# A change to a kernel

A Trainium2 kernel in raw Bass. Each change is traced through the code before it is run; then its result is given, and at the end why.

## The inputs

From the reference program:

~~~python
kernel_name = 'mk_gps_d2_gnn_r16_dc8b11'
~~~

The reference program's inputs, by name, type and shape:

~~~text
x: float32 [6250, 256]
src: int32 [106250]
dst: int32 [106250]
edge_attr_4: float32 [106250, 4]
edge_attr_8: float32 [106250, 8]
node_vec1: float32 [6250, 1]
L0_gnn_W: float32 [256, 256]
L0_gnn_att_src: float32 [4, 64]
L0_gnn_att_dst: float32 [4, 64]
L0_gnn_bias: float32 [256]
L0_mix_w_qkv: float32 [256, 768]
L0_mix_b_qkv: float32 [768]
L0_mix_kln_g: float32 [32]
L0_mix_kln_b: float32 [32]
L0_mix_vln_g: float32 [32]
L0_mix_vln_b: float32 [32]
L0_mix_w1: float32 [256, 256]
L0_mix_b1: float32 [256]
L0_mix_w2: float32 [256, 256]
L0_mix_b2: float32 [256]
L0_ffn_Wr: float32 [256, 8]
L0_ffn_br: float32 [8]
L0_ffn_W1: float32 [8, 256, 512]
L0_ffn_b1: float32 [8, 512]
L0_ffn_W2: float32 [8, 512, 256]
L0_ffn_b2: float32 [8, 256]
L0_ffn_gamma: float32 [256]
L0_ffn_beta: float32 [256]
L1_gnn_sc_w0: float32 [64, 64]
L1_gnn_sc_w1: float32 [64, 64]
L1_gnn_lin1_w0: float32 [64, 64]
L1_gnn_lin1_w1: float32 [64, 64]
L1_gnn_fc_w1: float32 [8, 64]
L1_gnn_fc_w2: float32 [64, 256]
L1_gnn_lin2_w00: float32 [64, 64]
L1_gnn_lin2_w01: float32 [64, 64]
L1_gnn_lin2_w10: float32 [64, 64]
L1_gnn_lin2_w11: float32 [64, 64]
L1_mix_Wqkv: float32 [1536, 256]
L1_mix_Wout: float32 [256, 512]
L1_mix_bout: float32 [256]
L1_ffn_attention_mask: float32 [8, 1, 1, 256]
L1_ffn_wr: float32 [256, 1]
L1_ffn_br: float32 [1]
L1_ffn_w1: float32 [256, 1024]
L1_ffn_b1: float32 [1024]
L1_ffn_w2: float32 [1024, 256]
L1_ffn_b2: float32 [256]
~~~

## The kernel

This version passes the check below. Parts that the changes do not touch are left out, as marked.

~~~python
from contextlib import ExitStack, contextmanager
import concourse.bass as bass
from concourse import mybir
F32 = mybir.dt.float32
I32 = mybir.dt.int32
BF16 = mybir.dt.bfloat16
U32 = mybir.dt.uint32
U16 = mybir.dt.uint16
ALU = mybir.AluOpType
ACT = mybir.ActivationFunctionType
AX = mybir.AxisListType
N = 6250
C = 256
R = 125
TILES = N // R
CH = 2 * R
CHUNKS = N // CH
E = 106250
P = 128
GT = 5
GE = P * GT
FULL = E // GE
GROUPS = FULL + 1
TAIL = (E - FULL * GE) // GT
ETILES = GROUPS * GT
SLOTS = 6
AHEAD = 3
W = 64
NPAD = N + W
# ... lines 30 to 40 left out
INV_SQRT3 = 3.0 ** -0.5
# ... lines 42 to 54 left out
def hold(eng, sem, value):
    eng.wait_ge(sem, value)
    eng.nop(nofuse=True)
# ... lines 58 to 70 left out
        last = nc.vector.tensor_scalar(xn[:, t, :], x[:, t, :], rn[:, t, 0:1], rn[:, t, 1:2], ALU.mult, ALU.add)
    return last
def front0(env):
    nc, a, sem, ident, ones, stats = (env[k] for k in ("nc", "a", "sem", "ident", "ones", "stats"))
# ... lines 75 to 80 left out
    with ExitStack() as ctx:
        sb = lambda n, s, d=F32: ctx.enter_context(nc.sbuf_tensor("f0_" + n, s, d))
        pb = lambda n, s: ctx.enter_context(nc.psum_tensor("f0_" + n, s, F32))
# ... lines 84 to 117 left out
        s_w = sem("f0_weights")
# ... lines 119 to 124 left out
        s_T = sem("f0_transposed")
        s_xnT = sem("f0_xnT")
        s_h = sem("f0_h")
# ... lines 128 to 134 left out
        s_acc = sem("f0_accumulated")
# ... lines 136 to 178 left out
        with nc.Block() as block:
# ... lines 180 to 297 left out
            def _(pe):
# ... lines 299 to 325 left out
                def sums(u, s):
                    for t in range(2):
                        i = 2 * u + t
                        pe.wait_ge(s_kvn, i + 1)
                        for g in range(2):
                            nc.tensor.matmul(pS[:, 129 * g:129 * g + 129], kvn[:, t, 258 + 128 * g:386 + 128 * g],
                                             kvn[:, t, 129 * g:129 * g + 129], start=False, stop=False,
                                             skip_group_check=True)
# ... lines 334 to 343 left out
                nc.tensor.matmul(pS[:, 0:258], env["zeros"][0:1, 0:128], env["zeros"][0:1, 0:258], start=True, stop=False,
                                 skip_group_check=True)
                nc.tensor.matmul(pK[:, 0:2], env["zeros"][0:1, 0:128], env["zeros"][0:1, 0:2], start=True, stop=False,
                                 skip_group_check=True)
# ... lines 348 to 372 left out
        with nc.Block() as block:
# ... lines 374 to 384 left out
            def _(pe):
# ... lines 386 to 413 left out
                nc.tensor.transpose(pT[0:8, 1, 0:R], amax[:, :], ident[0:R, 0:R]).then_inc(s_f["amT"], 1)
                pe.wait_ge(s_f["am1"], 1)
                nc.tensor.transpose(pT[0:1, 1, 128:136], am1[:, :], ident[0:8, 0:8]).then_inc(s_f["amr"], 1)
# ... lines 417 to 510 left out
def edge_indices(env):
    nc, a, sem, ident = (env[k] for k in ("nc", "a", "sem", "ident"))
    srcI, dstRel, baseF, spanI = (env[k] for k in ("srcI", "dstRel", "baseF", "spanI"))
    with ExitStack() as ctx:
        sb = lambda n, s, d=F32: ctx.enter_context(nc.sbuf_tensor("ei_" + n, s, d))
# ... lines 516 to 524 left out
        sp_ = sb("sp", [1, GROUPS])
# ... lines 526 to 530 left out
        with nc.Block() as block:
            @block.sync
            def _(sp):
# ... lines 534 to 539 left out
                for i in range(2):
                    sp.dma_start(gd[i, 0:FULL].rearrange("(b q o) -> q b o", q=QB, o=1), gm[:, :, i:i + 1])\
                      .then_inc(s_st, 16)
                    sp.dma_start(gd[i:i + 1, FULL:GROUPS], gmt[:, i:i + 1]).then_inc(s_st, 16)
                sp.wait_ge(s_st, 64)
                sp.dma_start(grow[:, :, :], gd.rearrange("(o i) g -> o i g", o=1)).then_inc(s_row, 16)
                sp.dma_start(gB[:, :], gd[0:1, :].broadcast_to([P, GROUPS])).then_inc(s_row, 16)
                sp.wait_ge(s_row, 32)
            @block.vector
            def _(v):
# ... lines 550 to 570 left out
                nc.vector.tensor_copy(baseF[:, :], grow[:, 0, :])
                nc.vector.tensor_tensor(out=sp_[:, :], in0=grow[:, 1, :], in1=grow[:, 0, :], op=ALU.subtract)
                v.drain()
                nc.vector.tensor_reduce(spanI[:, :], sp_[:, :], AX.X, ALU.max)
                nc.vector.tensor_tensor(out=dstRel[:, :].rearrange("p (g j) -> p g j", j=GT),
                                        in0=dstT[:, :].rearrange("p (g j) -> p g j", j=GT),
                                        in1=gB[:, :].unsqueeze(2).broadcast_to([P, GROUPS, GT]), op=ALU.subtract)
                v.drain()
            @block.tensor
            def _(pe):
                for i in range(2):
                    pe.wait_ge(s_mm if i == 0 else s_cv, 1)
                    for b in range(NB):
                        for j in range(GT):
                            last = nc.tensor.transpose(pt[:, NB * i + b, QB * j:QB * (j + 1)],
# ... lines 586 to 594 stand in the diff
        def _(pool):
            nc.gpsimd.iota(iotaI[:, :], pattern=[[1, W]], base=0, channel_multiplier=0).then_inc(s_i, 1)
        @block.vector
        def _(v):
            for t in zero:
# ... lines 600 to 606 stand in the diff
        one_pass()
# ... lines 608 to 614 stand in the diff
            def _(pool):
                m = len(dma_sems)
# ... lines 617 to 625 stand in the diff
    srcI, baseI = env["srcI"], env["baseI"]
    with ExitStack() as ctx:
        sb = lambda n, s, d=F32: ctx.enter_context(nc.sbuf_tensor("e0_" + n, s, d))
        pb = lambda n, s: ctx.enter_context(nc.psum_tensor("e0_" + n, s, F32))
        ix = sb("ix", [P, SLOTS, GT], I32)
        rows = sb("rows", [P, SLOTS, GT, TAB0])
        dw = sb("dw", [W, SLOTS, 24], BF16)
        oh = sb("oh", [P, SLOTS, GT, W])
        ohT = sb("ohT", [W, 2, GT, P], BF16)
        lg = sb("lg", [P, GT, 8])
        ee = sb("ee", [P, 4, GT, H0])
        msg = sb("msg", [P, 3, GT, TAB0])
        us = sb("us", [128, 2, TAB0])
        eye2 = sb("eye2", [128, W])
        pT = pb("pT", [W, 1024])
        pE = pb("pE", [P, 2, 512])
        pU = pb("pU", [128, 2, 512])
        pF = pb("pF", [128, 2, 512])
        s_gat = env["s_rows"]
        s_dw = [sem(f"e0_dw{i}") for i in range(SLOTS)]
        s_ix, s_oh, s_T, s_ohT, s_E, s_lg, s_ed, s_p, s_msg, s_acc, s_us, s_flip, s_add = (
            sem("e0_" + n) for n in ("ix", "oh", "T", "ohT", "E", "logits", "exponents", "p", "msg", "acc", "copied",
                                     "flip", "added"))
        with nc.Block() as block:
            @block.vector
            def _(v):
                nc.vector.tensor_tensor(out=eye2[:, :], in0=ident[:, 0:W], in1=ident[:, W:2 * W], op=ALU.add)
                v.drain()
        def one_pass():
            with nc.Block() as block:
                @block.gpsimd
                def _(pool):
                    def step(g, s, lo, hi):
                        hold(pool, s_ix, g + 1)
                        for j in range(GT):
                            nc.gpsimd.indirect_dma_start(
                                out=rows[:, s, j, :], out_offset=None, in_=env["tab0"],
                                in_offset=bass.IndirectOffsetOnAxis(ap=ix[:, s, j:j + 1], axis=0))\
                              .then_inc(s_gat[s], 16)
                    sweep(pool, GROUPS, step, SLOTS, AHEAD)
                @block.sync
                def _(sp):
                    def step(g, s, lo, hi):
# ... lines 669 to 671 left out
                        sp.dma_start(dw[:, s, :], env["dst_tab"][bass.ds(base, W), :]).then_inc(s_dw[s], 16)
                    sweep(sp, GROUPS, step, SLOTS, AHEAD)
                @block.scalar
                def _(act):
                    def stage(g, s, lo):
                        if lo >= SLOTS:
                            hold(act, s_msg, g - SLOTS + 1)
                        nc.scalar.copy(ix[:, s, :], srcI[:, bass.ds(g * GT, GT)]).then_inc(s_ix, 1)
# ... lines 680 to 686 left out
                    def copied(g, s, lo):
                        if lo >= 2:
                            hold(act, s_flip, g - 1)
                        hold(act, s_acc, g + 1)
                        nc.scalar.copy(us[:, s % 2, :], pU[:, s % 2, 0:TAB0]).then_inc(s_us, 1)
                    def step(g, s, lo, hi):
# ... lines 693 to 697 left out
                        if hi <= GROUPS - 3:
                            turn(g + 2, (s + 2) % SLOTS, lo + 2)
                        if lo >= 3:
                            hold(act, s_acc, g - 2)
                        hold(act, s_ed, g + 1)
                        nc.scalar.activation(msg[:, s % 3, :, C:TAB0], ee[:, 2 + s % 2, :, :], ACT.Exp).then_inc(s_p, 1)
                        if lo >= 2:
                            copied(g - 2, s, lo - 2)
                        if hi <= GROUPS - 4:
                            stage(g + 3, (s + 3) % SLOTS, lo + 3)
                        if lo == GROUPS - 1:
                            copied(g - 1, s + 1, lo)
                            copied(g, s, lo)
                    sweep(act, GROUPS, step, SLOTS, AHEAD)
                @block.vector
                def _(v):
# ... lines 714 to 720 stand in the diff
                        w = acc[:, :, bass.ds(base, W)]
                        nc.vector.tensor_tensor(out=w, in0=w,
                                                in1=pF[:, s % 2, 0:2 * W].rearrange("p (k n) -> p k n", k=2), op=ALU.add)
                        w = den[:, bass.ds(base, W)]
                        nc.vector.tensor_tensor(out=w, in0=w, in1=pF[0:H0, s % 2, 2 * W:3 * W], op=ALU.add).then_inc(s_add, 1)
                    def exponents(g, s, lo):
                        v.wait_ge(s_gat[s], (g // SLOTS + 1) * 16 * GT)
                        if lo >= 1:
                            v.wait_ge(s_ed, g)
# ... lines 730 to 734 left out
                        nc.vector.tensor_tensor(out=ee[:, 0, :, :], in0=rows[:, s, :, C:C + H0], in1=lg[:, :, 0:H0],
# ... lines 736 to 747 left out
                    def messages(g, s, lo):
                        v.wait_ge(s_p, g + 1)
                        nc.vector.tensor_tensor(
# ... lines 751 to 753 left out
                          .then_inc(s_msg, 1)
# ... lines 755 to 773 left out
                def _(pe):
                    def turn(g, s, lo):
# ... lines 776 to 780 left out
                        last.then_inc(s_T, 1)
# ... lines 782 to 790 left out
                    def sums(g, s, lo):
                        pe.wait_ge(s_msg, g + 1)
                        if lo >= 2:
                            pe.wait_ge(s_us, g - 1)
# ... lines 795 to 798 left out
                        last.then_inc(s_acc, 1)
                    def flip(g, s, lo):
                        pe.wait_ge(s_us, g + 1)
                        if lo >= 2:
                            pe.wait_ge(s_add, g - 1)
                        for k in range(2):
                            nc.tensor.matmul(pF[:, s % 2, k * W:k * W + W], us[:, s % 2, 128 * k:128 * k + 128],
                                             eye2[:, :], start=True, stop=True)
                        nc.tensor.matmul(pF[0:H0, s % 2, 2 * W:3 * W], us[:, s % 2, C:TAB0], eye2[:, :],
                                         start=True, stop=True).then_inc(s_flip, 1)
                    def step(g, s, lo, hi):
# ... lines 810 to 813 left out
                        if hi <= GROUPS - 3:
# ... lines 815 to 817 left out
                        if lo >= 3:
                            flip(g - 3, s + 1, lo - 3)
                        if hi <= GROUPS - 2:
                            logits(g + 1, (s + 1) % SLOTS, lo + 1)
                        if lo == GROUPS - 1:
                            sums(g - 1, (s - 1) % SLOTS, lo - 1)
                            flip(g - 2, s, lo)
                            sums(g, s, lo)
# ... lines 826 to 832 stand in the diff
def back0(env, acc, den):
    nc, a, sem, ident, ones, stats = (env[k] for k in ("nc", "a", "sem", "ident", "ones", "stats"))
    cv = env["chunk_view"]
    g0, g0b, pself = env["g0"], env["g0b"], env["pself"]
    x_v, tab_v, x1_v = cv(env["x_in"]), cv(env["tab0"]), cv(env["x_d"][0])
    with ExitStack() as ctx:
        sb = lambda n, s, d=F32: ctx.enter_context(nc.sbuf_tensor("b0_" + n, s, d))
        pb = lambda n, s: ctx.enter_context(nc.psum_tensor("b0_" + n, s, F32))
# ... lines 841 to 845 left out
        us = sb("us", [128, 2, 2, CH])
        ds_ = sb("ds", [H0, 2, CH])
# ... lines 848 to 859 left out
        pU, pN, pH, pO, pT = (pb("pU", [R, 2, 512]), pb("pN", [R, 512]), pb("pH", [128, 512]), pb("pO", [R, 2, 512]),
                              pb("pT", [128, 512]))
        pSum = pb("pSum", [128, 512])
        s_w, s_z = sem("b0_weights"), sem("b0_consts")
# ... lines 864 to 866 left out
        s_us, s_U, s_H, s_g, s_O, s_x1, s_var, s_rstd, s_rn, s_xn1, s_T, s_xT, s_dn, s_rd, s_sum, s_sc, s_xx = (
            sem("b0_" + n) for n in ("sums", "U", "H", "gelu", "O", "x1", "var", "rstd", "scales", "xn1", "T", "xT", "den",
# ... lines 869 to 888 left out
        with nc.Block() as block:
            @block.sync
            def _(sp):
                def load(u, s):
                    rows_dma(sp, xt[:, s, :, :], x_v[u], s_ld[s])
                    rows_dma(sp, ht[:, s, :, :], tab_v[u], s_ld[s])
                    sp.dma_start(xnT[:, s, :, :], env["xnT_d"][0][:, :, bass.ds(u * CH, CH)]).then_inc(s_ld[s], 16)
                def store(u, s):
# ... lines 897 to 899 left out
                    sp.dma_start(env["xnT_d"][1][:, :, bass.ds(u * CH, CH)], xT[:, s, :, :]).then_inc(s_sx[s], 16)
# ... lines 901 to 916 left out
            def _(act):
                def pick(u, s, lo):
# ... lines 919 to 921 left out
                    nc.scalar.copy(ds_[:, s, :], den[:, bass.ds(u * CH, CH)]).then_inc(s_us, 1)
# ... lines 923 to 939 left out
                def turn(u, s, lo):
# ... lines 941 to 943 left out
                    nc.scalar.copy(xT[:, s, :, :], pT[:, 0:2 * CH].rearrange("p (k n) -> p k n", k=2)).then_inc(s_xT, 1)
# ... lines 945 to 974 left out
            def _(v):
                def scales(u, s, lo):
                    if lo >= 2:
                        v.wait_ge(s_xx, u - 1)
                    nc.vector.tensor_copy(sc[:, s, :, :], sc_all[:, bass.ds(u * 2, 2), :]).then_inc(s_sc, 1)
# ... lines 980 to 985 left out
                def step(u, s, lo, hi):
# ... lines 987 to 992 left out
                    nc.vector.tensor_tensor(out=dn[:, :, :], in0=pN[:, 0:2 * H0].rearrange("p (t h) -> p t h", t=2),
                                            in1=pself[:, bass.ds(u * 2, 2), :], op=ALU.add).then_inc(s_dn, 1)
# ... lines 995 to 1026 left out
            def _(pe):
                def front(u, s, lo):
                    pe.wait_ge(s_us, u + 1)
# ... lines 1030 to 1082 left out
                nc.tensor.matmul(pSum[:, 0:2], env["zeros"][0:1, 0:128], env["zeros"][0:1, 0:2], start=True, stop=False,
                                 skip_group_check=True)
# ... lines 1085 to 1091 left out
def ffn0(env):
    nc, a, sem, ident, ones, stats = (env[k] for k in ("nc", "a", "sem", "ident", "ones", "stats"))
# ... lines 1094 to 1096 left out
    with ExitStack() as ctx:
        sb = lambda n, s, d=F32: ctx.enter_context(nc.sbuf_tensor("m_" + n, s, d))
        pb = lambda n, s: ctx.enter_context(nc.psum_tensor("m_" + n, s, F32))
# ... lines 1100 to 1123 left out
        s_w, s_l, s_act, s_l2, s_e, s_wb = (sem("m_" + n) for n in ("weights", "logits", "exp", "l2", "experts", "wB"))
# ... lines 1125 to 1127 left out
        s_H, s_g, s_O, s_Or, s_x2, s_var, s_rstd, s_xn2, s_T, s_xT = (
            sem("m_" + n) for n in ("H", "gelu", "O", "Oread", "x2", "var", "rstd", "xn2", "T", "xT"))
        with nc.Block() as block:
            @block.sync
            def _(sp):
# ... lines 1133 to 1138 left out
                for j in range(2):
                    e = sp.value_load(ei[0:1, j:j + 1], min_val=0, max_val=E8 - 1)
                    ix = bass.ds(e, 1)
# ... lines 1142 to 1354 left out
def front1(env):
    nc, a, sem, ident, ones = (env[k] for k in ("nc", "a", "sem", "ident", "ones"))
# ... lines 1357 to 1360 left out
    with ExitStack() as ctx:
        sb = lambda n, s, d=F32: ctx.enter_context(nc.sbuf_tensor("f1_" + n, s, d))
# ... lines 1363 to 1380 left out
        pb = lambda n, s: ctx.enter_context(nc.psum_tensor("f1_" + n, s, F32))
        pA, pKV, pY, pS = pb("pA", [128, 2, 512]), pb("pKV", [128, 4, 512]), pb("pY", [R, 512]), pb("pS", [128, 512])
        s_w, s_kvw, s_c, s_t, s_tc, s_m = (sem("f1_" + n) for n in ("weights", "kvweights", "consts", "T", "Tc", "mask"))
        s_ld = [sem("f1_load0"), sem("f1_load1")]
        s_st = [sem("f1_store0"), sem("f1_store1")]
        s_kv, s_sq, s_ss, s_sd, s_kvn, s_acc, s_Y, s_row = (
            sem("f1_" + n) for n in ("kv", "sq", "ss", "sd", "kvn", "acc", "Y", "rows"))
# ... lines 1388 to 1444 left out
        with nc.Block() as block:
            @block.sync
            def _(sp):
# ... lines 1448 to 1450 left out
                def step(u, s, lo, hi):
                    if lo >= 2:
                        sp.wait_ge(s_kv, (u - 1) * 4)
                    sp.dma_start(xnT[:, s, :, :], env["xnT_d"][2][:, :, bass.ds(u * CH, CH)]).then_inc(s_ld[s], 16)
# ... lines 1455 to 1462 left out
            def _(pe):
                def sums(u, t):
                    i = u * 2 + t
                    pe.wait_ge(s_kvn, 2 * i + 2)
                    for g in range(4):
                        last = nc.tensor.matmul(pS[:, 128 * g:128 * g + 128], kvn[:, t, HID + 128 * g:HID + 128 * g + 128],
                                                kvn[:, t, 128 * g:128 * g + 128], start=False, stop=False,
                                                skip_group_check=True)
                    last.then_inc(s_acc, 1)
# ... lines 1472 to 1494 left out
                nc.tensor.matmul(pS[:, :], env["zeros"][0:1, 0:128], env["zeros"][0:1, :], start=True, stop=False,
                                 skip_group_check=True)
# ... lines 1497 to 1521 left out
            def _(v):
                def normalize(u, h, lo):
# ... lines 1524 to 1527 left out
                    if lo >= 1:
                        v.wait_ge(s_acc, u * 2 + t - 1)
                    nc.vector.tensor_tensor(
                        out=kvn[:, t, HID * b:HID * b + HID].rearrange("p (h d) -> p h d", d=64),
                        in0=pKV[0:R, h, :].rearrange("p (h d) -> p h d", d=64),
                        in1=ri[:, b, :].unsqueeze(2).broadcast_to([R, 8, 64]), op=ALU.mult).then_inc(s_kvn, 1)
# ... lines 1534 to 1571 left out
def vector_rows():
    runs = []
    for c in range(3):
        for k in range(2):
            us = [u for u in range(64) if (64 + 3 * u + c) // 128 == k]
            runs.append((k, (64 + 3 * us[0] + c) % 128, c, us[0], len(us)))
    return runs
def edges1(env, z):
    nc, a, sem, ident = (env[k] for k in ("nc", "a", "sem", "ident"))
    srcI, baseI = env["srcI"], env["baseI"]
    PAIRS = (GT + 1) // 2
    with ExitStack() as ctx:
        sb = lambda n, s, d=F32: ctx.enter_context(nc.sbuf_tensor("e1_" + n, s, d))
        pb = lambda n, s: ctx.enter_context(nc.psum_tensor("e1_" + n, s, F32))
        ix = sb("ix", [P, SLOTS, GT], I32)
        rows = sb("rows", [P, 3, GT, C])
        es = sb("es", [P, SLOTS, GT, 8])
        ea = sb("ea", [P, SLOTS, GT, 4])
        esT = sb("esT", [8 * GT, 2, P])
# ... lines 1591 to 1608 stand in the diff
            @block.gpsimd
            def _(pool):
                nc.gpsimd.memset(w1[:, :, :], 0.0)
                nc.gpsimd.memset(w2[:, :, :], 0.0)
                for t in (env["b1_sc"], env["b1_lin2"]):
                    nc.gpsimd.memset(t[:, :, :], 0.0)
                pool.drain().then_inc(s_wz, 1)
            @block.sync
            def _(sp):
# ... lines 1618 to 1635 left out
        def one_pass():
            with nc.Block() as block:
                @block.gpsimd
                def _(pool):
                    def step(g, s, lo, hi):
                        hold(pool, s_ix, g + 1)
                        for j in range(GT):
                            nc.gpsimd.indirect_dma_start(
                                out=rows[:, s % 3, j, :], out_offset=None, in_=env["tab1"],
                                in_offset=bass.IndirectOffsetOnAxis(ap=ix[:, s, j:j + 1], axis=0))\
                              .then_inc(s_gat[s], 16)
                    sweep(pool, GROUPS, step, SLOTS, AHEAD)
                @block.sync
                def _(sp):
                    def step(g, s, lo, hi):
                        if lo >= SLOTS:
                            sp.wait_ge(s_T, g - SLOTS + 1)
                            sp.wait_ge(s_oh, g - SLOTS + 1)
                        n, e8, e4 = (TAIL, es_t, ea_t) if lo == GROUPS - 1 else (P, es_v[g], ea_v[g])
                        sp.dma_start(es[0:n, s, :, :].rearrange("p j f -> p (j f)"), e8).then_inc(s_es[s], 16)
                        sp.dma_start(ea[0:n, s, :, :].rearrange("p j f -> p (j f)"), e4).then_inc(s_es[s], 16)
                    sweep(sp, GROUPS, step, SLOTS, AHEAD)
                @block.scalar
                def _(act):
                    def stage(g, s, lo):
                        if lo >= 3:
                            hold(act, s_msg, PAIRS * (g - 2))
                        nc.scalar.copy(ix[:, s, :], srcI[:, bass.ds(g * GT, GT)]).then_inc(s_ix, 1)
                    def front(g, s, lo):
                        if lo >= 2:
                            hold(act, s_F, g - 1)
                        hold(act, s_T, g + 1)
                        nc.scalar.copy(esT[:, s % 2, :], pT).then_inc(s_esT, 1)
                        if lo >= 2:
                            hold(act, s_W, PAIRS * (g - 1))
                        hold(act, s_F, g + 1)
# ... lines 1672 to 1682 stand in the diff
                                stage(i, i, i)
                            front(0, 0, 0)
                        if lo >= 1 and hi <= GROUPS - 3:
# ... lines 1686 to 1738 stand in the diff
                    sweep(v, GROUPS, step, SLOTS, AHEAD)
                @block.tensor
                def _(pe):
                    def front(g, s, lo):
                        if lo >= 1:
                            pe.wait_ge(s_h, g)
                        hold(pe, s_es[s], (g // SLOTS + 1) * 32)
                        nc.tensor.transpose(pT, es[:, s, :, :].rearrange("p j f -> p (j f)"), ident[:, :])\
                          .then_inc(s_T, 1)
                    def first(g, s):
                        hold(pe, s_esT, g + 1)
                        for i in range(PAIRS):
                            last = nc.tensor.matmul(pH[:, P * i:P * (i + 1)], w1[:, i, :], esT[:, s % 2, :],
                                                    start=True, stop=True)
                        last.then_inc(s_F, 1)
                    def second(g, s, lo):
                        pe.wait_ge(s_h, g + 1)
                        for j in range(GT):
                            if lo >= 1 and j % 2 == 0:
                                pe.wait_ge(s_msg, (g - 1) * PAIRS + j // 2 + 1)
                            last = nc.tensor.matmul(pW[:, j // 2, 256 * (j % 2):256 * (j % 2) + 256],
                                                    hT[:, s % 2, j // 2, :], w2[:, j % 2, :], start=True, stop=True)
                            if j % 2 or j == GT - 1:
                                last.then_inc(s_W, 1)
                    def sums(g, s, lo):
# ... lines 1764 to 1789 stand in the diff
                            first(0, 0)
                        if hi <= GROUPS - 2:
                            front(g + 1, (s + 1) % SLOTS, lo + 1)
                        second(g, s, lo)
                        if hi <= GROUPS - 2:
# ... lines 1795 to 1809 stand in the diff
    for r in range(2):
        for i, n in enumerate(("L1_gnn_lin2_w10", "L1_gnn_lin2_w11")):
# ... lines 1812 to 1818 stand in the diff
def back1(env, z):
    nc, a, sem, ident, stats, attr = (env[k] for k in ("nc", "a", "sem", "ident", "stats", "attr"))
    cv = env["chunk_view"]
    x2_v, xn_v, out_v = cv(env["x_d"][1]), cv(env["xn3"]), cv(env["out"])
    wsel = env["wsel"]
    INV2 = 128.0 ** -0.5
    with ExitStack() as ctx:
        sb = lambda n, s, d=F32: ctx.enter_context(nc.sbuf_tensor("b1_" + n, s, d))
        pb = lambda n, s: ctx.enter_context(nc.psum_tensor("b1_" + n, s, F32))
        sc_w, lin2, w1011 = env["b1_sc"], env["b1_lin2"], env["b1_w1011"]
# ... lines 1829 to 1842 left out
        pA, pB = pb("pA", [R, 2, 512]), pb("pB", [R, 2, 512])
        s_w = sem("b1_weights")
# ... lines 1845 to 1849 left out
        with nc.Block() as block:
            @block.gpsimd
            def _(pool):
                nc.gpsimd.memset(mhalf[:, :], -0.5)
                pool.drain()
            @block.sync
            def _(sp):
                sp.dma_start(bout[:, :], row_bc(a["L1_mix_bout"], R)).then_inc(s_w, 16)
                sp.dma_start(wr[:, :], a["L1_ffn_wr"].rearrange("k o -> o k").broadcast_to([R, C])).then_inc(s_w, 16)
                sp.dma_start(br[:, :], a["L1_ffn_br"].rearrange("(o n) -> o n", o=1).broadcast_to([R, 1])).then_inc(s_w, 16)
                sp.wait_ge(s_w, 48)
# ... lines 1861 to 1874 stand in the diff
            def _(sp):
                def load(u, s):
                    rows_dma(sp, xt[:, s, :, :], x2_v[u], s_ld[s])
                    sp.dma_start(xnT[:, s, :, :], env["xnT_d"][2][:, :, bass.ds(u * CH, CH)]).then_inc(s_ld[s], 16)
                def store(u, s):
                    sp.wait_ge(s_y, u + 1)
                    rows_dma(sp, out_v[u], yy[:, s, :, :], s_st[s])
                    rows_dma(sp, xn_v[u], xn[:, s, :, :], s_st[s])
# ... lines 1883 to 1902 left out
            def _(act):
                def pick(u, s, lo):
                    if lo >= 2:
                        hold(act, s_A, u - 1)
                    nc.scalar.copy(zs[:, s, :, :], z[:, :, bass.ds(u * CH, CH)]).then_inc(s_zs, 1)
# ... lines 1908 to 1971 left out
def ffn1(env):
    nc, a, sem, ident, ones, wsel = (env[k] for k in ("nc", "a", "sem", "ident", "ones", "wsel"))
# ... lines 1974 to 1980 left out
    with ExitStack() as ctx:
        sb = lambda n, s, d=F32: ctx.enter_context(nc.sbuf_tensor("o_" + n, s, d))
        pb = lambda n, s: ctx.enter_context(nc.psum_tensor("o_" + n, s, F32))
# ... lines 1984 to 1987 left out
        before = sb("before", [R, R])
# ... lines 1989 to 1991 left out
        neg, flip, off = sb("neg", [R, TILES]), sb("flip", [R, TILES]), sb("off", [R, 2, TILES])
# ... lines 1993 to 1999 left out
        last_ = sb("last", [R, 1 + TILES])
# ... lines 2001 to 2009 left out
        pI, pF = sb("p_i", [R, 1], I32), sb("p_f", [R, 1])
# ... lines 2011 to 2016 left out
        ix = sb("ix", [R, 4, 2], I32)
# ... lines 2018 to 2025 left out
        s_w, s_rung, s_cnt, s_tot, s_A, s_B = (sem("o_" + n) for n in ("weights", "rungs", "counts", "totals", "onehots",
                                                                      "gathered"))
        s_gat, s_sc = env["s_rows"][0:4], env["s_rows"][4:6]
        s_ix, s_T, s_xT, s_H, s_g, s_O, s_y, s_o = (
            sem("o_" + n) for n in ("ix", "T", "xT", "H", "gelu", "O", "y", "out"))
# ... lines 2031 to 2193 left out
        with nc.Block() as block:
# ... lines 2195 to 2218 left out
            def _(act):
# ... lines 2220 to 2226 left out
                def copied(u, s, lo):
                    if lo >= 4:
                        hold(act, s_o, u - 3)
                    hold(act, s_O, u + 1)
                    n = C * tiles(lo)
                    nc.scalar.copy(yo[:, s, :, :].rearrange("p t c -> p (t c)")[:, 0:n], pO[:, s % 2, 0:n])\
                      .then_inc(s_y, 1)
# ... lines 2234 to 2330 left out
        def sem(name):
            used.append(ctx.enter_context(nc.semaphore(name)))
            return used[-1]
        env["sem"] = sem
# ... lines 2335 to 2340 left out
def gps_kernel(nc, a, out):
# ... lines 2342 to 2345 left out
    with nc.allow_non_contiguous_dma(reason="bias columns and rows of a strided weight"), ExitStack() as ctx:
        sb = lambda n, s, d=F32: ctx.enter_context(nc.sbuf_tensor(n, s, d))
        env = dict(
# ... lines 2349 to 2356 left out
            ident=sb("ident", [128, 128]), ones=sb("ones", [128, 128]), zeros=sb("zeros", [1, 512]),
            stats=sb("stats", [R, TILES, 2]),
            spanI=sb("span", [1, 1], I32),
# ... lines 2360 to 2363 left out
            dstRel=sb("dst_rel", [P, ETILES]),
            baseF=sb("base_f", [1, GROUPS]), baseI=sb("base", [1, GROUPS], I32),
            iotaI=sb("iota_i", [P, W], I32), iotaW=sb("iota", [P, W]))
        env["s_rows"] = [ctx.enter_context(nc.semaphore(f"edge_rows{i}")) for i in range(SLOTS)]
        ident, ones, zeros = env["ident"], env["ones"], env["zeros"]
        with phase(env):
            s_zero = env["sem"]("const_zeroed")
# ... lines 2371 to 2384 left out
        with ExitStack() as first:
            acc = first.enter_context(nc.sbuf_tensor("sum0", [128, 2, NPAD], F32))
# ... lines 2387 to 2397 left out
            z = second.enter_context(nc.sbuf_tensor("sum1", [128, 4, NPAD], F32))
# ... lines 2399 to 2422 left out
~~~

## The check

Each version is built for the chip and then run in the instruction-level simulator with its race detector on. The run must end, and the outputs must be finite and agree with the reference within bounds. A version can fail by a data race, a semaphore race, a deadlock, NaN or inf, wrong values, a read of memory that it has not written, or a refusal by the build. The simulator fills memory that was never written with NaN and refuses most reads of bytes that still belong to an earlier tile. The race detector takes semaphore waits and drains, with what follows from them, as order. Queue order serves between TensorE's matmuls and transposes, except in the row-tile case below; on another engine it does not order a compute instruction's write after an earlier compute instruction's read, whatever the distance. It also counts as data races, when nothing orders them, two engines on one PSUM bank and 32-partition quadrant, reads included; two matmuls from different row tiles of one tiling mode into one bank and quadrant; and two Pool instructions in which different Q7 cores both read or both write the same 16 partitions, the cores being counted from each operand's start partition. A wait on an engine's compute instruction covers its earlier compute instructions. Most reads of SBUF or PSUM bytes last written under another tensor's name are refused, padding included.

## Change 1, to the kernel above

~~~diff
--- before.py
+++ after.py
@@ -586,9 +586,9 @@
                                                        stf[:, i, b, :].rearrange("q (p j) -> q p j", j=GT)[:, :, j],
                                                        ident[0:QB, 0:QB])
                         last.then_inc(s_t, 1)
-def edge_passes(env, layer, zero, one_pass, dma_sems, sems):
+def edge_passes(env, layer, iotaW, zero, one_pass, dma_sems, sems):
     nc, sem = env["nc"], env["sem"]
-    iotaI, iotaW, baseI, baseF, spanI = (env[k] for k in ("iotaI", "iotaW", "baseI", "baseF", "spanI"))
+    iotaI, baseI, baseF, spanI = (env[k] for k in ("iotaI", "baseI", "baseF", "spanI"))
     s_i = sem(f"window_iota{layer}")
     with nc.Block() as block:
         @block.gpsimd
@@ -600,7 +600,7 @@
                 nc.vector.memset(t, 0.0)
             nc.vector.tensor_copy(baseI[:, :], baseF[:, :])
             v.wait_ge(s_i, 1)
-            nc.vector.tensor_copy(iotaW[:, :], iotaI[:, :])
+            nc.vector.tensor_copy(iotaW, iotaI[:, :])
             v.drain()
     span = nc.values_load(spanI[0:1, 0:1], min_val=0, max_val=N - 1)
     with nc.Fori(0, span + 1, W):
@@ -608,7 +608,7 @@
         with nc.Block() as block:
             @block.vector
             def _(v):
-                nc.vector.tensor_scalar(iotaW[:, :], iotaW[:, :], float(W), None, ALU.add)
+                nc.vector.tensor_scalar(iotaW, iotaW, float(W), None, ALU.add)
                 nc.vector.tensor_scalar(baseI[:, :], baseI[:, :], float(W), float(N), ALU.add, ALU.min)
                 v.drain()
             @block.gpsimd
@@ -617,9 +617,9 @@
                 nc.gpsimd.inc_swdge_sem(dma_sems, [-(-(GROUPS - i) // m) * GT * 16 for i in range(m)], mode="sub")
                 for s in sems:
                     pool.sem_clear(s)
-def one_hots(nc, env, out, g):
+def one_hots(nc, env, iota, out, g):
     return nc.vector.tensor_tensor(
-        out=out, in0=env["iotaW"][:, :].unsqueeze(1).broadcast_to([P, GT, W]),
+        out=out, in0=iota.unsqueeze(1).broadcast_to([P, GT, W]),
         in1=env["dstRel"][:, bass.ds(g * GT, GT)].unsqueeze(2).broadcast_to([P, GT, W]), op=ALU.is_equal)
 def edges0(env, acc, den):
     nc, sem, ident = (env[k] for k in ("nc", "sem", "ident"))
@@ -714,7 +714,7 @@
                     def hots(g, s, lo):
                         if lo >= SLOTS:
                             v.wait_ge(s_acc, g - SLOTS + 1)
-                        one_hots(nc, env, oh[:, s, :, :], g).then_inc(s_oh, 1)
+                        one_hots(nc, env, env["iotaW"][:, :], oh[:, s, :, :], g).then_inc(s_oh, 1)
                     def add(g, s):
                         base = v.value_load(baseI[0:1, bass.ds(g, 1)], min_val=0, max_val=N)
                         v.wait_ge(s_flip, g + 1)
@@ -826,7 +826,7 @@
                             flip(g - 1, s + 1, lo)
                             flip(g, s, lo)
                     sweep(pe, GROUPS, step, SLOTS, AHEAD)
-        edge_passes(env, 0, [acc[:, :, :], den[:, :]], one_pass, s_gat,
+        edge_passes(env, 0, env["iotaW"][:, :], [acc[:, :, :], den[:, :]], one_pass, s_gat,
                     s_dw + [s_ix, s_oh, s_T, s_ohT, s_E, s_lg, s_ed, s_p, s_msg, s_acc, s_us, s_flip, s_add])
 def row_bc(ap, parts):
     return ap.rearrange("(o n) -> o n", o=1).broadcast_to([parts, ap.shape[0]])
@@ -1591,18 +1591,17 @@
         w1 = sb("w1", [8 * GT, PAIRS, 128])
         w2 = sb("w2", [128, 2, C])
         hT = sb("hT", [128, 2, PAIRS, P])
-        ohu = sb("ohu", [P, GT, W])
         oh = sb("oh", [P, 2, GT, 4, W])
         msg = sb("msg", [P, 2, GT, 8, 64])
-        us = sb("us", [128, 2, 512])
         pH = pb("pH", [128, 512])
         pT = pH[0:8 * GT, P * PAIRS:P * (PAIRS + 1)]
-        pW, pU, pF = pb("pW", [P, 3, 512]), pb("pU", [128, 2, 512]), pb("pF", [128, 2, 512])
+        pW, pU, pI = pb("pW", [P, 3, 512]), pb("pU", [128, 2, 512]), pb("pI", [P, 512])
+        iota = pI[:, 0:W]
         s_wt, s_wz = sem("e1_weights"), sem("e1_zeroed")
         s_gat = env["s_rows"]
         s_es = [sem(f"e1_es{i}") for i in range(SLOTS)]
-        s_ix, s_T, s_esT, s_F, s_h, s_W, s_msg, s_oh, s_acc, s_us, s_flip, s_add = (
-            sem("e1_" + n) for n in ("ix", "T", "esT", "F", "silu", "W", "msg", "oh", "acc", "copied", "flip", "added"))
+        s_ix, s_T, s_esT, s_F, s_h, s_W, s_msg, s_oh, s_acc, s_add = (
+            sem("e1_" + n) for n in ("ix", "T", "esT", "F", "silu", "W", "msg", "oh", "acc", "added"))
         SILU_NORM = 1.679
         blk = lambda s, j, i: msg[:, s, j, :, :].rearrange("p b c -> p (b c)")[:, 64 * i:64 * i + 64]
         with nc.Block() as block:
@@ -1672,11 +1671,6 @@
                         nc.scalar.activation(hT[:, s % 2, :, :],
                                              pH[:, 0:128 * PAIRS].rearrange("p (i e) -> p i e", e=128)[:, :, 0:P],
                                              ACT.Silu, scale=8.0 ** -0.5).then_inc(s_h, 1)
-                    def copied(g, s, lo):
-                        if lo >= 2:
-                            hold(act, s_flip, g - 1)
-                        hold(act, s_acc, g + 1)
-                        nc.scalar.copy(us[:, s % 2, :], pU[:, s % 2, :]).then_inc(s_us, 1)
                     def step(g, s, lo, hi):
                         if lo == 0:
                             for i in range(3):
@@ -1686,53 +1680,45 @@
                             stage(g + 2, (s + 2) % SLOTS, lo + 2)
                         if hi <= GROUPS - 2:
                             front(g + 1, (s + 1) % SLOTS, lo + 1)
-                        if lo >= 1:
-                            copied(g - 1, s + 1, lo - 1)
-                        if lo == GROUPS - 1:
-                            copied(g, s, lo)
                     sweep(act, GROUPS, step, SLOTS, AHEAD)
                 @block.vector
                 def _(v):
                     def add(g, s):
                         base = v.value_load(baseI[0:1, bass.ds(g, 1)], min_val=0, max_val=N)
-                        v.wait_ge(s_flip, g + 1)
+                        v.wait_ge(s_acc, g + 1)
                         w = z[:, :, bass.ds(base, W)]
-                        f = pF[:, s % 2, :].rearrange("p (k h n) -> p k h n", k=4, h=2)
-                        nc.vector.tensor_tensor(out=w, in0=w, in1=f[:, :, 0, :], op=ALU.add)
-                        v.drain()
-                        nc.vector.tensor_tensor(out=w, in0=w, in1=f[:, :, 1, :], op=ALU.add).then_inc(s_add, 1)
+                        nc.vector.tensor_tensor(out=w, in0=w, in1=pU[:, s % 2, 0:4 * W].rearrange("p (k n) -> p k n", k=4),
+                                                op=ALU.add).then_inc(s_add, 1)
                     def step(g, s, lo, hi):
-                        if lo >= 1:
-                            v.wait_ge(s_oh, g)
-                        one_hots(nc, env, ohu[:, :, :], g)
-                        v.drain()
                         if lo >= 2:
-                            v.wait_ge(s_acc, g - 1)
+                            if lo >= 3:
+                                v.wait_ge(s_add, g - 2)
+                            add(g - 2, s)
                         v.wait_ge(s_es[s], (g // SLOTS + 1) * 32)
-                        nc.vector.tensor_tensor(
-                            out=oh[:, s % 2, :, :, :], in0=ohu[:, :, :].unsqueeze(2).broadcast_to([P, GT, 4, W]),
-                            in1=ea[:, s, :, :].unsqueeze(3).broadcast_to([P, GT, 4, W]), op=ALU.mult)\
-                          .then_inc(s_oh, 1)
+                        for j in range(GT):
+                            last = nc.vector.scalar_tensor_tensor(
+                                out=oh[:, s % 2, j, :, :], in0=iota.unsqueeze(1).broadcast_to([P, 4, W]),
+                                scalar=env["dstRel"][:, bass.ds(g * GT + j, 1)],
+                                in1=ea[:, s, j, :].unsqueeze(2).broadcast_to([P, 4, W]),
+                                op0=ALU.is_equal, op1=ALU.mult)
+                        last.then_inc(s_oh, 1)
                         v.wait_ge(s_gat[s], (g // SLOTS + 1) * 16 * GT)
-                        for j in range(GT):
-                            if j % 2 == 0:
-                                v.wait_ge(s_W, g * PAIRS + j // 2 + 1)
-                            wj = pW[:, j // 2, 256 * (j % 2):256 * (j % 2) + 256]
-                            wa = wj.rearrange("p (b q c) -> p b q c", b=2, q=2)
-                            m = msg[:, s % 2, j, :, :].rearrange("p (b q) c -> p b q c", b=2)
-                            nc.vector.tensor_tensor(out=m[:, :, 0, :], in0=wa[:, :, 0, :],
-                                                    in1=rows[:, s % 3, j, 0:64].unsqueeze(1).broadcast_to([P, 2, 64]),
-                                                    op=ALU.mult)
-                            last = nc.vector.tensor_tensor(
-                                out=m[:, :, 1:4, :], in0=wa[:, :, 1:2, :].broadcast_to([P, 2, 3, 64]),
-                                in1=rows[:, s % 3, j, 64:256].rearrange("p (q c) -> p q c", q=3).unsqueeze(1)
-                                .broadcast_to([P, 2, 3, 64]), op=ALU.mult)
-                            if j % 2 or j == GT - 1:
-                                last.then_inc(s_msg, 1)
-                        if lo >= 3:
-                            add(g - 3, s + 1)
+                        for i in range(PAIRS):
+                            n = min(2, GT - 2 * i)
+                            js = slice(2 * i, 2 * i + n)
+                            v.wait_ge(s_W, g * PAIRS + i + 1)
+                            wa = pW[:, i, 0:256 * n].rearrange("p (j b q c) -> p j b q c", j=n, b=2, q=2)
+                            m = msg[:, s % 2, js, :, :].rearrange("p j (b q) c -> p j b q c", b=2)
+                            x0 = rows[:, s % 3, js, 0:64].unsqueeze(2).broadcast_to([P, n, 2, 64])
+                            nc.vector.tensor_tensor(out=m[:, :, :, 0, :], in0=wa[:, :, :, 0, :], in1=x0, op=ALU.mult)
+                            for j in range(n):
+                                last = nc.vector.tensor_tensor(
+                                    out=m[:, j, :, 1:4, :], in0=wa[:, j, :, 1:2, :].broadcast_to([P, 2, 3, 64]),
+                                    in1=rows[:, s % 3, 2 * i + j, 64:256].rearrange("p (q c) -> p q c", q=3).unsqueeze(1)
+                                    .broadcast_to([P, 2, 3, 64]), op=ALU.mult)
+                            last.then_inc(s_msg, 1)
                         if lo == GROUPS - 1:
-                            for i in (2, 1, 0):
+                            for i in (1, 0):
                                 v.drain()
                                 add(g - i, s + i)
                             v.drain()
@@ -1764,26 +1750,20 @@
                         pe.wait_ge(s_msg, (g + 1) * PAIRS)
                         pe.wait_ge(s_oh, g + 1)
                         if lo >= 2:
-                            hold(pe, s_us, g - 1)
-                        for pair in range(0, GT, 2):
-                            for c in range(4):
-                                for j in range(pair, min(pair + 2, GT)):
-                                    h = W * (j % 2 if j < GT - 1 else c in (1, 2))
-                                    m = msg[:, s % 2, j, :, :]
-                                    u8 = pU[h:h + W, s % 2, :].rearrange("p (b c) -> p b c", b=8)
-                                    last = nc.tensor.matmul(
-                                        u8[:, 0:4, :] if c == 0 else u8[:, 3 + c:8:4 - c, :], oh[:, s % 2, j, c, :],
-                                        m[:, 0:4, :] if c == 0 else m[:, 4:5 + c:c, :],
-                                        start=pair + c == 0, stop=j == GT - 1 and c >= 2, skip_group_check=True)
+                            pe.wait_ge(s_add, g - 1)
+                        def job(j, b, c, q, k, w, first):
+                            return nc.tensor.matmul(pU[q:q + 64, s % 2, k * W:k * W + w * W], msg[:, s % 2, j, b, :],
+                                                    oh[:, s % 2, j, c:c + w, :].rearrange("p c n -> p (c n)"),
+                                                    start=first, stop=j == GT - 1, skip_group_check=True)
+                        for j in range(GT):
+                            job(j, 0, 0, 0, 0, 1, j == 0)
+                            job(j, 1, 0, 64, 1, 1, j == 0)
+                            job(j, 4, 1, 0, 1, 3, False)
+                            for c in range(1, 4):
+                                job(j, 4 + c, c, 64, 0, 1, False)
+                            for c in range(1, 3):
+                                last = job(j, 1 + c, 0, 64, 1 + c, 1, False)
                         last.then_inc(s_acc, 1)
-                    def flip(g, s, lo):
-                        pe.wait_ge(s_us, g + 1)
-                        if lo >= 2:
-                            pe.wait_ge(s_add, g - 1)
-                        for k in range(4):
-                            last = nc.tensor.transpose(pF[:, s % 2, 128 * k:128 * k + 128],
-                                                       us[:, s % 2, 128 * k:128 * k + 128], ident[:, :])
-                        last.then_inc(s_flip, 1)
                     def step(g, s, lo, hi):
                         if lo == 0:
                             front(0, 0, 0)
@@ -1795,15 +1775,11 @@
                             first(g + 1, s + 1)
                         if lo >= 1:
                             sums(g - 1, s + 1, lo - 1)
-                        if lo >= 2:
-                            flip(g - 2, s, lo - 2)
                         if lo == GROUPS - 1:
-                            flip(g - 1, s + 1, lo)
                             sums(g, s, lo)
-                            flip(g, s, lo)
                     sweep(pe, GROUPS, step, SLOTS, AHEAD)
-        edge_passes(env, 1, [z[:, :, :]], one_pass, s_gat,
-                    s_es + [s_ix, s_T, s_esT, s_F, s_h, s_W, s_msg, s_oh, s_acc, s_us, s_flip, s_add])
+        edge_passes(env, 1, iota, [z[:, :, :]], one_pass, s_gat,
+                    s_es + [s_ix, s_T, s_esT, s_F, s_h, s_W, s_msg, s_oh, s_acc, s_add])
 def back1_loads(env, sp):
     a, s_w = env["a"], env["s_b1w"]
     sc_w, lin2, w1011 = env["b1_sc"], env["b1_lin2"], env["b1_w1011"]
@@ -1812,7 +1788,7 @@
             sp.dma_start(w1011[64 * r:64 * r + 64, i, :], a[n]).then_inc(s_w, 16)
     sp.dma_start(sc_w[0:64, 0, 0:64], a["L1_gnn_sc_w0"]).then_inc(s_w, 16)
     sp.dma_start(lin2[0:64, 0, 0:64], a["L1_gnn_lin2_w00"]).then_inc(s_w, 16)
-    sp.dma_start(lin2[64:128, 3, 0:64], a["L1_gnn_lin2_w01"]).then_inc(s_w, 16)
+    sp.dma_start(lin2[64:128, 0, 0:64], a["L1_gnn_lin2_w01"]).then_inc(s_w, 16)
     for k, p, c, u, n in vector_rows():
         sp.dma_start(sc_w[p:p + 3 * (n - 1) + 1:3, k, 64 + c:64 + 3 * 63 + c + 1:3],
                      a["L1_gnn_sc_w1"][u:u + n, :]).then_inc(s_w, 16)
@@ -1861,14 +1837,14 @@
             @block.vector
             def _(v):
                 v.wait_ge(env["s_b1w"], 16 * (7 + len(vector_rows())))
-                for (b, p), w, c in zip(((0, 64), (1, 0), (1, 64), (2, 0), (2, 64), (3, 0)), (1, 1, 1, 0, 0, 0),
+                for (b, p), w, c in zip(((1, 64), (2, 64), (3, 64), (1, 0), (2, 0), (3, 0)), (1, 1, 1, 0, 0, 0),
                                         (0, 1, 2) * 2):
                     nc.vector.tensor_copy(vec(lin2, b)[p:p + 64, :, c], w1011[p:p + 64, w, :])
                 v.drain()
                 nc.vector.tensor_scalar(sc_w[:, :, :], sc_w[:, :, :], SIN8 / 8.0, None, ALU.mult)
                 nc.vector.tensor_scalar(lin2[:, :, :], lin2[:, :, :], COS8 * INV2 * 20.0 ** -0.5, None, ALU.mult)
                 v.drain()
-                nc.vector.tensor_scalar(lin2[64:128, 3, :], lin2[64:128, 3, :], INV_SQRT3, None, ALU.mult)
+                nc.vector.tensor_scalar(lin2[64:128, 0, :], lin2[64:128, 0, :], INV_SQRT3, None, ALU.mult)
                 v.drain()
         with nc.Block() as block:
             @block.sync
~~~

### Trace

1. The diff, hunk by hunk.
- `edge_passes` takes `iotaW` as an argument; the copy and the `+W` update write through it.
- `one_hots` takes `iota`; edges0 passes `env["iotaW"][:, :]`, the same SBUF tensor.
- edges1 buffers: `ohu`, `us`, `pF`, `s_us`, `s_flip` go; `pI` [P, 512] F32 in PSUM comes, `iota = pI[:, 0:W]`.
- ScalarE: `copied` and its calls go.
- VectorE `add`: waits on `s_acc`, reads `pU[:, s % 2, 0:256]`, one add, no drain.
- VectorE `step`: `add(g - 2, s)` moves to the top behind `s_add`; five `scalar_tensor_tensor` write `oh`; `msg` is written per pair; the tail is `(1, 0)`.
- TensorE `sums`: waits on `s_add`; `msg` becomes stationary, `oh` moving; `flip` goes.
- The layer 1 call passes `iota` and a shorter clear list.
- back1: `w01` goes to `lin2[64:128, 0]`; the `(b, p)` table and the `INV_SQRT3` scale move.

2. PSUM space. `pH` 1 bank, `pW` 3, `pU` 2, `pI` 1: 7 of 8. SBUF shrinks.

3. Operand legality. `tensor_copy(iotaW, iotaI)` writes fp32 into PSUM, a 4-byte write. The Trainium skill, page "PSUM — Partial Sum Buffer", allows VectorE at most one tensor input from PSUM. The new `scalar_tensor_tensor` has `in0` in PSUM, while `in1=ea` and the scalar `dstRel` are SBUF and both start at partition 0. The `add` and `msg` products each have one PSUM input. The access patterns have at most three free dims: `m[:, :, :, 0, :]` is [P, n, 2, 64]. One point is open. The scalar `env["dstRel"][:, bass.ds(g * GT + j, 1)]` has a register-held offset wherever `sweep` runs a hardware loop. `sweep` is left out, and the Trainium skill does not say whether a pointer scalar may take such an offset.

4. Who writes `iota` first? The first block of `edge_passes` copies into `pI[:, 0:64]` and ends with `v.drain()`. Only VectorE touches that bank, so no two engines meet on it. The update between passes is also followed by `v.drain()`.

5. Semaphore counts, with FULL = 106250 // 640 = 166, GROUPS = 167 and PAIRS = 3. `s_oh` rises once per step. `s_msg` rises three times per step, for pairs n = 2, 2, 1, which matches `(g + 1) * PAIRS`. `s_add` gets adds 0..164 from steps 2..166 and adds 165 and 166 from the tail, 167 in all. The slots are consistent: `add(g - 2, s)` has the parity of g - 2, and the tail uses `s + 1` for 165 and `s` for 166.

6. Is there a cycle? VectorE step g waits for `s_acc >= g - 1`, which is `sums(g - 2)`, issued in TensorE step g - 1. That call needs `s_msg >= 3(g - 1)` and `s_oh >= g - 1` from VectorE step g - 2, and `s_add >= g - 3`, which is add(g - 4) at the top of step g - 2. All of these are earlier. `second(g)` needs `s_msg` of step g - 1. In the last step `sums(165)` needs `s_add >= 164` and `sums(166)` needs `s_add >= 165`, which add(164) gives at the top of step 166. Nothing waits in a circle.

7. The removed waits. `v.wait_ge(s_acc, g - 1)` guarded the `oh` and `msg` slot `s % 2` against `sums(g - 2)`. `add(g - 2)` now holds `v.wait_ge(s_acc, g + 1)` with its own g, which is the same value g - 1, and it stands before those writes. `v.wait_ge(s_oh, g)` guarded only `ohu`, which is gone. `hold(pe, s_us, g - 1)` guarded `pU`; `pe.wait_ge(s_add, g - 1)` orders `sums(g)` after add(g - 2), the reader of that bank. While add(g - 2) reads bank `s % 2`, `sums(g - 1)` writes the other bank.

8. Successive adds on overlapping windows of `z`. Step 3 waits for `s_add >= 1`, which is add(0), before add(1). Step 100 waits for `s_add >= 98`, which is add(97), before add(98). In the tail each add follows a `v.drain()`. The memset of `z` is drained in an earlier block.

9. Neighbours on VectorE. The five `oh` writes go to disjoint `j`. The `msg` writes split into q = 0 and q = 1..3. The reads of `ea` stay behind `s_es` and are released by `s_oh` on the last instruction. The `pW` reads of pair i follow `s_W >= 3g + i + 1` and are released by `s_msg`. A wait on the last instruction covers the earlier ones.

10. Accumulation bits in `pU`. The same skill page says `first_mm` clears the bank's bits only in the quadrants written, and that a matmul without it overwrites where a bit is clear.
- j = 0, `job(0, 0, 0, 0, 0, 1, True)`: clears quadrants 0-1 and writes columns 0:64.
- `job(0, 1, 0, 64, 1, 1, True)`: clears quadrants 2-3 and writes columns 64:128.
- Block 4 against `oh` c = 1..3 (192 columns) overwrites 64:256 of the lower half.
- Blocks 5, 6, 7 go to the upper half, columns 0:64: the first overwrites and the other two add.
- Blocks 2 and 3 overwrite upper columns 128:192 and 192:256.

All 128 × 256 elements that `add` reads are written, and j = 1..4 accumulate. Every matmul contracts over partitions 0..127, so only column tiles differ and queue order serves.

11. Old layout of `z`. With `u8` as eight blocks:
- c = 0 gave u0..u3 from m0..m3.
- c = 1 gave `u8[4:8:3]` = u4, u7 from `m[4:6:1]` = m4, m5.
- c = 2 gave u5, u7 from m4, m6.
- c = 3 gave u6, u7 from m4, m7.

After the transpose block b sat at (k, p) = (b // 2, 64·(b % 2)). So u1..u3 were at (0,64), (1,0), (1,64), u4..u6 at (2,0), (2,64), (3,0), and u7 at (3,64). This agrees with the old table and with `lin2[64:128, 3]`.

12. New layout. u0 is at (0,0). m1, m2, m3 against c = 0 are at (1,64), (2,64), (3,64). m4 against c = 1..3 is at (1,0), (2,0), (3,0). The dot block u7 is at (0,64). The new table lists exactly these, with w = 1,1,1,0,0,0 and c = 0,1,2. `w01` and `INV_SQRT3` move to (0,64), and `w00` stays at (0,0). `w1011` is loaded in both partition halves, so each copy starts on the same partition on both sides. The one-hot product `(iota == dstRel) * ea` equals the old two-step form. The back1 matmuls that read `zs` and `lin2` are left out.

13. Weighing. No printed line gives an unordered access, a miscount or a misplaced block. The riskiest new access is `add` reading `pU` directly, which `v.wait_ge(s_acc, g + 1)` and `pe.wait_ge(s_add, g - 1)` close. The open risk is a refusal by the build of the register-offset scalar of step 3, and the printed lines do not show one. The forecast is a pass.

Verdict before the run: it passes the check (chance of passing: 66 in 100).

### Result

The version passed the check. It also gave the right result on a Trainium2 chip.

## Why change 1 passed

A near version failed with a data race:

~~~text
RaceCondition: Single-core race (core 0)
READ(sum1) without proper synchronization with prior op WRITE(sum1) which is DVE instruction #3466, but this READ is only synchronized with DVE instructions through #3465.
Prior Instruction I-8345 : DVE TensorTensor out=[dt.float32@sum1_set:R[DVE_tmp_8348][[25256, 128], [6314, 4], [1, 64]]] in=[dt.float32@sum1_set:R[DVE_tmp_8348][[25256, 128], [6314, 4], [1, 64]], dt.float32@e1_pU_set:[[1024, 128], [1, 256]]] op=AluOpType.add  update:S[e1_added]++1
[cut]
~~~

From that version to this one:

~~~diff
--- before.py
+++ after.py
@@ -1692,4 +1692,6 @@
                     def step(g, s, lo, hi):
                         if lo >= 2:
+                            if lo >= 3:
+                                v.wait_ge(s_add, g - 2)
                             add(g - 2, s)
                         v.wait_ge(s_es[s], (g // SLOTS + 1) * 32)
~~~

The weakest place is the read-modify-write of `z` (tensor `sum1`) in `add`: `nc.vector.tensor_tensor(out=w, in0=w, in1=pU[...], op=ALU.add)`. Its window starts at a register-held `base`, so successive groups may overlap. The change moved `add(g - 2, s)` to the top of `step` and removed both drains in the loop: the one inside `add` and the one after `one_hots`. In the kernel before the change a drain always stood between two adds.

The deciding rule is the check's own: only semaphore waits and drains order a VectorE read after a VectorE write. The Trainium skill, page "VectorE: DVE Perf Modes", also states that a same-engine read-after-write is not made safe by the pipeline flush.

The line that keeps it right is `v.wait_ge(s_add, g - 2)`. Add k raises `s_add` to k + 1, so step g waits for add(g - 3) before add(g - 2).

The near version lacks that wait. Its message names the prior write: I-8345, out `sum1`, input `e1_pU`, `S[e1_added]++1`, which is `add`. The reader is cut; the only printed reader of `z` inside the loop is `add` itself, and the added wait stands directly before it. Synchronisation ends at #3465, one short of #3466. The wait on `s_acc >= g - 1` reaches, through `sums(g - 2)`, `s_add >= g - 3` and `s_msg >= 3(g - 1)`, the last `msg` product of step g - 2. That covers add(g - 4) and stops just before add(g - 3). The near version on a chip: not run.

The trace in hindsight. The forecast was right. Step 8 decided it: step 3 waits for `s_add >= 1`, add(0), before add(1); step 100 waits for 98, add(97), before add(98). Both recount, and this is the pair that the near version left open. Step 13 named the `pU` read as the riskiest access; the near version's message points to the `z` window of step 8. Step 7 did not list the two removed drains. The pass settles the doubt of step 3: the build accepted the `dstRel` scalar at `bass.ds(g * GT + j, 1)`. Steps 3 and 6 rested on the left-out `sweep`, and step 12 on the left-out back1 matmuls; the right values confirm that layout.

To carry over. When a change removes drains from a VectorE loop or moves an in-place add on a window with a register-held offset, check that between each add and the previous one stands an explicit drain or a wait that covers the previous add, such as a wait for its own semaphore count. A wait that passes through another engine may cover only an older add, so count which one it reaches.
